# Cross-attention phase: slot schedule of the key-scan units, and the order of the maximum-combining step on the vector engine

A Trainium2 kernel in raw Bass, reviewed for correctness before it was run.

## The reference

~~~python
import numpy as np
import jax
import jax.numpy as jnp
def _softmax(x, axis=-1):
    return jax.nn.softmax(x, axis=axis)
def _gelu(x):
    return jax.nn.gelu(x, approximate=True)
def _silu(x):
    return jax.nn.silu(x)
def _sigmoid(x):
    return jax.nn.sigmoid(x)
def _layernorm(x, axis=-1, eps=1e-05):
    m = jnp.mean(x, axis=axis, keepdims=True)
    v = jnp.var(x, axis=axis, keepdims=True)
    return (x - m) / jnp.sqrt(v + eps)
def _scatter_add(tgt, idx, src, axis=0):
    return tgt.at[idx].add(src)
def _segment_sum(src, seg, n):
    return jax.ops.segment_sum(src, seg, n)
kernel_name = 'mk_xattn_seq_d2_seqx_r8_dc13a5'
def setup_inputs(seed: int=0):
    np.random.seed(seed)
    _w = jnp.asarray
    def _rec_inputs():
        import jax
        import jax.numpy as jnp
        _rk = jax.random.key(seed)
        x = -0.0001951 + 1 * jax.random.normal(jax.random.fold_in(_rk, 1), (32, 56, 128), jnp.float32)
        _lenS = 56 - jax.random.randint(jax.random.fold_in(_rk, 7), (32,), 0, max(1, 56 // 4) + 1, jnp.int32)
        _lenS2 = 1500 - jax.random.randint(jax.random.fold_in(_rk, 8), (32,), 0, max(1, 1500 // 4) + 1, jnp.int32)
        _ctx_1024P = jax.random.normal(jax.random.fold_in(_rk, 11), (32, 16, 128), jnp.float32)
        _ctx_1024c = jax.random.dirichlet(jax.random.fold_in(_rk, 511), 0.3 * jnp.ones((16,), jnp.float32), (32, 1500))
        _ctx_1024t = jnp.einsum('bsk,bkd->bsd', _ctx_1024c, _ctx_1024P)
        _ctx_1024t = _ctx_1024t * jax.lax.rsqrt(jnp.mean(jnp.square(_ctx_1024t)) + 1e-12) * 0.953939
        ctx_1024 = -4.82715e-05 + 0.999928 * (_ctx_1024t + 0.3 * jax.random.normal(jax.random.fold_in(_rk, 611), (32, 1500, 128), jnp.float32))
        _validS = jnp.arange(56)[None, :] < _lenS[:, None]
        _validS2 = jnp.arange(1500)[None, :] < _lenS2[:, None]
        _causal = jnp.tril(jnp.ones((56, 56), dtype=bool))
        mask_BxS_bf0 = jnp.logical_not(jnp.ones((32, 56), dtype=bool))
        return (x, ctx_1024, mask_BxS_bf0)
    x, ctx_1024, mask_BxS_bf0 = _rec_inputs()
    def _L0_xattn_setup():
        import jax, jax.numpy as jnp
        import numpy as np
        B, T, J, C, H = (16, 56, 56, 128, 16)
        HD = C // H
        NEG_INF = float('-inf')
        def _layernorm(x, g, b, eps=1e-05):
            mu = jnp.mean(x, axis=-1, keepdims=True)
            var = jnp.var(x, axis=-1, keepdims=True)
            return (x - mu) * jax.lax.rsqrt(var + eps) * g + b
        def _heads(x):
            Bv, S, _ = x.shape
            return x.reshape(Bv, S, H, HD).transpose(0, 2, 1, 3)
        def _merge(x):
            Bv, _, S, _ = x.shape
            return x.transpose(0, 2, 1, 3).reshape(Bv, S, C)
        def _forward(tgt, src, sa_wqkv, sa_wproj, sa_bproj, ed_wkv, ed_wq, ed_wproj, ed_bproj, ff_w1, ff_b1, ff_w2, ff_b2, ln1_g, ln1_b, ln2_g, ln2_b, ln3_g, ln3_b, tgt_padding_mask):
            scale = C ** (-0.5)
            x = _layernorm(tgt, ln1_g, ln1_b)
            qkv = x @ sa_wqkv
            q, k, v = (_heads(t) for t in jnp.split(qkv, 3, axis=-1))
            wei = jnp.einsum('bhtd,bhsd->bhts', q, k) * scale
            causal = jnp.tril(jnp.ones((T, T), bool))
            wei = jnp.where(causal[None, None], wei, NEG_INF)
            wei = jnp.where(tgt_padding_mask[:, None, None, :], NEG_INF, wei)
            wei = jax.nn.softmax(wei, axis=-1)
            sa_out = _merge(jnp.einsum('bhts,bhsd->bhtd', wei, v)) @ sa_wproj + sa_bproj
            result = tgt + sa_out
            xq = _layernorm(result, ln2_g, ln2_b)
            xs = _layernorm(src, ln2_g, ln2_b)
            kv = xs @ ed_wkv
            k2, v2 = (_heads(t) for t in jnp.split(kv, 2, axis=-1))
            q2 = _heads(xq @ ed_wq)
            wei2 = jnp.einsum('bhtd,bhjd->bhtj', q2, k2) * scale
            wei2 = jax.nn.softmax(wei2, axis=-1)
            ed_out = _merge(jnp.einsum('bhtj,bhjd->bhtd', wei2, v2)) @ ed_wproj + ed_bproj
            result = result + ed_out
            h = jax.nn.relu(_layernorm(tgt, ln3_g, ln3_b) @ ff_w1 + ff_b1)
            result = result + (h @ ff_w2 + ff_b2)
            return result
        key = jax.random.key(seed)
        ks = jax.random.split(key, 16)
        s = 0.02
        return {'tgt': jax.random.normal(ks[0], (B, T, C), jnp.float32), 'src': jax.random.normal(ks[1], (B, J, C), jnp.float32), 'sa_wqkv': jax.random.normal(ks[2], (C, 3 * C), jnp.float32) * s, 'sa_wproj': jax.random.normal(ks[3], (C, C), jnp.float32) * s, 'sa_bproj': jnp.zeros((C,), jnp.float32), 'ed_wkv': jax.random.normal(ks[4], (C, 2 * C), jnp.float32) * s, 'ed_wq': jax.random.normal(ks[5], (C, C), jnp.float32) * s, 'ed_wproj': jax.random.normal(ks[6], (C, C), jnp.float32) * s, 'ed_bproj': jnp.zeros((C,), jnp.float32), 'ff_w1': jax.random.normal(ks[7], (C, 4 * C), jnp.float32) * s, 'ff_b1': jnp.zeros((4 * C,), jnp.float32), 'ff_w2': jax.random.normal(ks[8], (4 * C, C), jnp.float32) * s, 'ff_b2': jnp.zeros((C,), jnp.float32), 'ln1_g': jnp.ones((C,), jnp.float32), 'ln1_b': jnp.zeros((C,), jnp.float32), 'ln2_g': jnp.ones((C,), jnp.float32), 'ln2_b': jnp.zeros((C,), jnp.float32), 'ln3_g': jnp.ones((C,), jnp.float32), 'ln3_b': jnp.zeros((C,), jnp.float32), 'tgt_padding_mask': jnp.zeros((B, T), bool)}
    _L0_xattn_all = _L0_xattn_setup()
    _L0_xattn_in = {k: v for k, v in _L0_xattn_all.items() if k in ('sa_wqkv', 'sa_wproj', 'sa_bproj', 'ed_wkv', 'ed_wq', 'ed_wproj', 'ed_bproj', 'ff_w1', 'ff_b1', 'ff_w2', 'ff_b2', 'ln1_g', 'ln1_b', 'ln2_g', 'ln2_b', 'ln3_g', 'ln3_b')}
    del _L0_xattn_all
    def _L1_xattn_setup():
        import jax, jax.numpy as jnp
        import numpy as np
        B, N, DIM = (2, 256, 128)
        HEADS, DH = (16, 64)
        SEG = 64
        NPM = 16
        NM = 16
        DFF = int(DIM * 4 * 2 / 3)
        EPS = 1.1920929e-07
        def rms_norm(x, w):
            return x * jax.lax.rsqrt(jnp.mean(x * x, axis=-1, keepdims=True) + EPS) * w
        key = jax.random.key(seed)
        ks = jax.random.split(key, 10)
        p = lambda i, shape: jax.random.normal(ks[i], shape, jnp.float32) * 0.02
        return {'x': jax.random.normal(ks[0], (B, N, DIM), jnp.float32), 'mem_out': jax.random.normal(ks[1], (B, N, DIM), jnp.float32), 'attn_norm_w': jnp.ones((DIM,), jnp.float32), 'to_qkv_w': p(2, (DIM, 3 * HEADS * DH)), 'to_out_w': p(3, (HEADS * DH, DIM)), 'persist_mem': jax.random.normal(ks[4], (HEADS, NPM, DH), jnp.float32), 'mem_pool_norm_w': jnp.ones((DIM,), jnp.float32), 'to_mem_tokens_w': p(5, (DIM, DIM)), 'ff_norm_w': jnp.ones((DIM,), jnp.float32), 'ff_w1': p(6, (DIM, 2 * DFF)), 'ff_b1': jnp.zeros((2 * DFF,), jnp.float32), 'ff_w2': p(7, (DFF, DIM)), 'ff_b2': jnp.zeros((DIM,), jnp.float32)}
    _L1_xattn_all = _L1_xattn_setup()
    _L1_xattn_in = {k: v for k, v in _L1_xattn_all.items() if k in ('attn_norm_w', 'to_qkv_w', 'to_out_w', 'persist_mem', 'mem_pool_norm_w', 'to_mem_tokens_w', 'ff_norm_w', 'ff_w1', 'ff_b1', 'ff_w2', 'ff_b2')}
    del _L1_xattn_all
    return {'x': x, 'ctx_1024': ctx_1024, 'mask_BxS_bf0': mask_BxS_bf0, 'L0_xattn_sa_wqkv': _L0_xattn_in['sa_wqkv'], 'L0_xattn_sa_wproj': _L0_xattn_in['sa_wproj'], 'L0_xattn_sa_bproj': _L0_xattn_in['sa_bproj'], 'L0_xattn_ed_wkv': _L0_xattn_in['ed_wkv'], 'L0_xattn_ed_wq': _L0_xattn_in['ed_wq'], 'L0_xattn_ed_wproj': _L0_xattn_in['ed_wproj'], 'L0_xattn_ed_bproj': _L0_xattn_in['ed_bproj'], 'L0_xattn_ff_w1': _L0_xattn_in['ff_w1'], 'L0_xattn_ff_b1': _L0_xattn_in['ff_b1'], 'L0_xattn_ff_w2': _L0_xattn_in['ff_w2'], 'L0_xattn_ff_b2': _L0_xattn_in['ff_b2'], 'L0_xattn_ln1_g': _L0_xattn_in['ln1_g'], 'L0_xattn_ln1_b': _L0_xattn_in['ln1_b'], 'L0_xattn_ln2_g': _L0_xattn_in['ln2_g'], 'L0_xattn_ln2_b': _L0_xattn_in['ln2_b'], 'L0_xattn_ln3_g': _L0_xattn_in['ln3_g'], 'L0_xattn_ln3_b': _L0_xattn_in['ln3_b'], 'L1_xattn_attn_norm_w': _L1_xattn_in['attn_norm_w'], 'L1_xattn_to_qkv_w': _L1_xattn_in['to_qkv_w'], 'L1_xattn_to_out_w': _L1_xattn_in['to_out_w'], 'L1_xattn_persist_mem': _L1_xattn_in['persist_mem'], 'L1_xattn_mem_pool_norm_w': _L1_xattn_in['mem_pool_norm_w'], 'L1_xattn_to_mem_tokens_w': _L1_xattn_in['to_mem_tokens_w'], 'L1_xattn_ff_norm_w': _L1_xattn_in['ff_norm_w'], 'L1_xattn_ff_w1': _L1_xattn_in['ff_w1'], 'L1_xattn_ff_b1': _L1_xattn_in['ff_b1'], 'L1_xattn_ff_w2': _L1_xattn_in['ff_w2'], 'L1_xattn_ff_b2': _L1_xattn_in['ff_b2']}
def reference(x, ctx_1024, mask_BxS_bf0, L0_xattn_sa_wqkv, L0_xattn_sa_wproj, L0_xattn_sa_bproj, L0_xattn_ed_wkv, L0_xattn_ed_wq, L0_xattn_ed_wproj, L0_xattn_ed_bproj, L0_xattn_ff_w1, L0_xattn_ff_b1, L0_xattn_ff_w2, L0_xattn_ff_b2, L0_xattn_ln1_g, L0_xattn_ln1_b, L0_xattn_ln2_g, L0_xattn_ln2_b, L0_xattn_ln3_g, L0_xattn_ln3_b, L1_xattn_attn_norm_w, L1_xattn_to_qkv_w, L1_xattn_to_out_w, L1_xattn_persist_mem, L1_xattn_mem_pool_norm_w, L1_xattn_to_mem_tokens_w, L1_xattn_ff_norm_w, L1_xattn_ff_w1, L1_xattn_ff_b1, L1_xattn_ff_w2, L1_xattn_ff_b2):
    import jax
    import jax.numpy as jnp
    def _L0_xattn_ref(tgt, src, sa_wqkv, sa_wproj, sa_bproj, ed_wkv, ed_wq, ed_wproj, ed_bproj, ff_w1, ff_b1, ff_w2, ff_b2, ln1_g, ln1_b, ln2_g, ln2_b, ln3_g, ln3_b, tgt_padding_mask):
        import jax, jax.numpy as jnp
        import numpy as np
        B, T, J, C, H = (16, 56, 56, 128, 16)
        HD = C // H
        NEG_INF = float('-inf')
        def _layernorm(x, g, b, eps=1e-05):
            mu = jnp.mean(x, axis=-1, keepdims=True)
            var = jnp.var(x, axis=-1, keepdims=True)
            return (x - mu) * jax.lax.rsqrt(var + eps) * g + b
        def _heads(x):
            Bv, S, _ = x.shape
            return x.reshape(Bv, S, H, HD).transpose(0, 2, 1, 3)
        def _merge(x):
            Bv, _, S, _ = x.shape
            return x.transpose(0, 2, 1, 3).reshape(Bv, S, C)
        def _forward(tgt, src, sa_wqkv, sa_wproj, sa_bproj, ed_wkv, ed_wq, ed_wproj, ed_bproj, ff_w1, ff_b1, ff_w2, ff_b2, ln1_g, ln1_b, ln2_g, ln2_b, ln3_g, ln3_b, tgt_padding_mask):
            scale = C ** (-0.5)
            x = _layernorm(tgt, ln1_g, ln1_b)
            qkv = x @ sa_wqkv
            q, k, v = (_heads(t) for t in jnp.split(qkv, 3, axis=-1))
            wei = jnp.einsum('bhtd,bhsd->bhts', q, k) * scale
            causal = jnp.tril(jnp.ones((T, T), bool))
            wei = jnp.where(causal[None, None], wei, NEG_INF)
            wei = jnp.where(tgt_padding_mask[:, None, None, :], NEG_INF, wei)
            wei = jax.nn.softmax(wei, axis=-1)
            sa_out = _merge(jnp.einsum('bhts,bhsd->bhtd', wei, v)) @ sa_wproj + sa_bproj
            result = tgt + sa_out
            xq = _layernorm(result, ln2_g, ln2_b)
            xs = _layernorm(src, ln2_g, ln2_b)
            kv = xs @ ed_wkv
            k2, v2 = (_heads(t) for t in jnp.split(kv, 2, axis=-1))
            q2 = _heads(xq @ ed_wq)
            wei2 = jnp.einsum('bhtd,bhjd->bhtj', q2, k2) * scale
            wei2 = jax.nn.softmax(wei2, axis=-1)
            ed_out = _merge(jnp.einsum('bhtj,bhjd->bhtd', wei2, v2)) @ ed_wproj + ed_bproj
            result = result + ed_out
            h = jax.nn.relu(_layernorm(tgt, ln3_g, ln3_b) @ ff_w1 + ff_b1)
            result = result + (h @ ff_w2 + ff_b2)
            return result
        return _forward(tgt, src, sa_wqkv, sa_wproj, sa_bproj, ed_wkv, ed_wq, ed_wproj, ed_bproj, ff_w1, ff_b1, ff_w2, ff_b2, ln1_g, ln1_b, ln2_g, ln2_b, ln3_g, ln3_b, tgt_padding_mask)
    def _L1_xattn_ref(x, mem_out, attn_norm_w, to_qkv_w, to_out_w, persist_mem, mem_pool_norm_w, to_mem_tokens_w, ff_norm_w, ff_w1, ff_b1, ff_w2, ff_b2):
        import jax, jax.numpy as jnp
        import numpy as np
        B, N, DIM = (2, 256, 128)
        HEADS, DH = (16, 64)
        SEG = 64
        NPM = 16
        NM = 16
        DFF = int(DIM * 4 * 2 / 3)
        EPS = 1.1920929e-07
        def rms_norm(x, w):
            return x * jax.lax.rsqrt(jnp.mean(x * x, axis=-1, keepdims=True) + EPS) * w
        b, n, _ = x.shape
        split_heads = lambda t: t.reshape(b, -1, HEADS, DH).transpose(0, 2, 1, 3)
        pooled = rms_norm(mem_out.mean(axis=1), mem_pool_norm_w)
        mem_tok = jnp.broadcast_to((pooled @ to_mem_tokens_w)[:, None, :], (b, NM, DIM))
        _, k_c, v_c = jnp.split(mem_tok @ to_qkv_w, 3, axis=-1)
        k_extra, v_extra = (split_heads(k_c), split_heads(v_c))
        xn = rms_norm(x, attn_norm_w)
        q, k, v = jnp.split(xn @ to_qkv_w, 3, axis=-1)
        q, k, v = (split_heads(q), split_heads(k), split_heads(v))
        pos = jnp.arange(n)
        inv = 1.0 / 10000.0 ** (jnp.arange(0, DH, 2, dtype=jnp.float32) / DH)
        ang = jnp.repeat(pos[:, None].astype(jnp.float32) * inv[None, :], 2, axis=-1)
        cos, sin = (jnp.cos(ang), jnp.sin(ang))
        def rope(t):
            z = t.reshape(t.shape[:-1] + (-1, 2))
            rh = jnp.stack([-z[..., 1], z[..., 0]], axis=-1).reshape(t.shape)
            return t * cos + rh * sin
        q, k = (rope(q), rope(k))
        pm = jnp.broadcast_to(persist_mem[None], (b, HEADS, NPM, DH))
        kf = jnp.concatenate([k_extra, pm, k], axis=2)
        vf = jnp.concatenate([v_extra, pm, v], axis=2)
        P = NPM + NM
        ki = jnp.arange(kf.shape[2])[None, :]
        qi = pos[:, None]
        causal = qi >= ki - P
        seg = qi // SEG == (ki - P) // SEG
        mask = causal & seg | (ki < P)
        scores = jnp.einsum('bhid,bhjd->bhij', q, kf) * DH ** (-0.5)
        scores = jnp.where(mask[None, None], scores, -1e+30)
        probs = jax.nn.softmax(scores, axis=-1)
        o = jnp.einsum('bhij,bhjd->bhid', probs, vf)
        attn_out = o.transpose(0, 2, 1, 3).reshape(b, n, HEADS * DH) @ to_out_w
        x = x + attn_out
        h = rms_norm(x, ff_norm_w) @ ff_w1 + ff_b1
        a, g = jnp.split(h, 2, axis=-1)
        x = x + jax.nn.silu(g) * a @ ff_w2 + ff_b2
        return x
    x = _L0_xattn_ref(x, ctx_1024, L0_xattn_sa_wqkv, L0_xattn_sa_wproj, L0_xattn_sa_bproj, L0_xattn_ed_wkv, L0_xattn_ed_wq, L0_xattn_ed_wproj, L0_xattn_ed_bproj, L0_xattn_ff_w1, L0_xattn_ff_b1, L0_xattn_ff_w2, L0_xattn_ff_b2, L0_xattn_ln1_g, L0_xattn_ln1_b, L0_xattn_ln2_g, L0_xattn_ln2_b, L0_xattn_ln3_g, L0_xattn_ln3_b, mask_BxS_bf0)
    x = _L1_xattn_ref(x, ctx_1024, L1_xattn_attn_norm_w, L1_xattn_to_qkv_w, L1_xattn_to_out_w, L1_xattn_persist_mem, L1_xattn_mem_pool_norm_w, L1_xattn_to_mem_tokens_w, L1_xattn_ff_norm_w, L1_xattn_ff_w1, L1_xattn_ff_b1, L1_xattn_ff_w2, L1_xattn_ff_b2)
    return x
_drawn_inputs = setup_inputs
def setup_inputs(seed=0):
    import zlib
    import numpy as np
    out = dict(_drawn_inputs(seed))
    spreads = {'L0_xattn_sa_bproj': (0.0, 0.1),
     'L0_xattn_ed_bproj': (0.0, 0.1),
     'L0_xattn_ff_b1': (0.0, 0.1),
     'L0_xattn_ff_b2': (0.0, 0.1),
     'L0_xattn_ln1_g': (1.0, 0.6),
     'L0_xattn_ln1_b': (0.0, 0.8),
     'L0_xattn_ln2_g': (1.0, 0.6),
     'L0_xattn_ln2_b': (0.0, 0.8),
     'L0_xattn_ln3_g': (1.0, 0.6),
     'L0_xattn_ln3_b': (0.0, 0.8),
     'L1_xattn_attn_norm_w': (1.0, 0.6),
     'L1_xattn_mem_pool_norm_w': (1.0, 0.6),
     'L1_xattn_ff_norm_w': (1.0, 0.6),
     'L1_xattn_ff_b1': (0.0, 0.8),
     'L1_xattn_ff_b2': (0.0, 0.1)}
    factors = {'L0_xattn_sa_wqkv': 3.559,
     'L0_xattn_sa_wproj': 3.525,
     'L0_xattn_ed_wq': 200.0,
     'L1_xattn_to_mem_tokens_w': 5.988,
     'L1_xattn_ff_w1': 4.641,
     'L1_xattn_ff_w2': 4.566}
    for name, (base, spread) in spreads.items():
        noise = np.random.default_rng([zlib.crc32(name.encode()), seed]).standard_normal(out[name].shape)
        drawn = base * np.exp(spread * noise) if base else spread * noise
        out[name] = jnp.asarray(drawn.astype(out[name].dtype))
    for name, factor in factors.items():
        out[name] = (out[name] * factor).astype(out[name].dtype)
    return out
~~~

## The kernel before

This version passed the check below.

Parts that the change does not touch are left out, as marked.

~~~python
from contextlib import ExitStack
import numpy as np
import concourse.bass as bass
from concourse import mybir
F32 = mybir.dt.float32
F16 = mybir.dt.float16
BF16 = mybir.dt.bfloat16
I32 = mybir.dt.int32
ALU = mybir.AluOpType
ACT = mybir.ActivationFunctionType
AX = mybir.AxisListType
B, T, C = 32, 56, 128
J = 1500
H0, D0 = 16, 8
H1, D1 = 16, 64
NPAIR = B // 2
TP = 64
KT, KP = 12, 125
KEY = 128
JP = KT * KEY
FF0 = 512
U = 4
DFF, DFFP = 341, 384
PREFIX, NM = 32, 16
# ... lines 25 to 47 left out
CONST_WIDTH = 128 + 16 + 2 + 2 + 64 + NK1 + 64 + 64 + 1
def program(nc, dram):
    ctx = ExitStack()
    with ctx:
        def sb(name, shape, dt=F32):
            return ctx.enter_context(nc.sbuf_tensor(name + "_sb", shape, dt))
        def sem(name):
            return ctx.enter_context(nc.semaphore(name))
        ps_a = ctx.enter_context(nc.psum_tensor("ps_a", [128, 1024], F32))
        ps_b = ctx.enter_context(nc.psum_tensor("ps_b", [128, 1024], F32))
        ps_c = ctx.enter_context(nc.psum_tensor("ps_c", [128, 1024], F32))
        ps_d = ctx.enter_context(nc.psum_tensor("ps_d", [128, 1024], F32))
# ... lines 60 to 75 left out
        NJ = H1 // 2
# ... lines 77 to 88 left out
        def sbe(name, shape, dt=F32):
            return early.enter_context(nc.sbuf_tensor(name + "_sb", shape, dt))
# ... lines 91 to 100 left out
        def sbm(name, shape, dt=F32):
            return self_only.enter_context(nc.sbuf_tensor(name + "_sb", shape, dt))
# ... lines 103 to 141 left out
        per = dict(context_in=16, sums_ready=1, pool_done=1, pooled=1, st_ready=1, stats_ready=1, z_ready=3, t_done=3, xs_ready=3,
                   k_done=3, khigh_ready=3, klow_ready=3, keys_in=144, v_done=3, values_ready=3,
                   scan_done=12, best_ready=12, neg_ready=1, neg_t_done=1,
                   shift_ready=1, shift_in=32, scores_done=12, probs_ready=12, pv_done=12, o_read=1,
                   o_t_done=1, o_rows_ready=1, o_rows_t_done=1, on_ready=1)
        Q = {n: context_in if n == "context_in" else [sem(f"cross_{n}{r}") for r in range(3)] if n.endswith("_in") else sem("cross_" + n) for n in per}
        ln_chain, sum_chain, cleared = sem("ln_chain"), sem("sum_chain"), sem("cleared")
        NLN = 9
# ... lines 150 to 180 left out
        with self_only, ExitStack() as p1:
            def sb1(name, shape, dt=F32):
                return p1.enter_context(nc.sbuf_tensor(name + "_sb", shape, dt))
# ... lines 184 to 206 left out
            NIT = NPAIR // U
# ... lines 208 to 211 left out
            S = {n: sem("self_" + n) for n in names}
            A = {n: sem("rows_" + n) for n in ("z_ready", "zt_done", "xn3_ready", "xn1_ready", "r1_ready", "z2_ready", "z2t_done",
                                               "xq_ready", "q2_done", "q_high", "q_high_out", "q_low_out")}
            dve1, ln_rows = sem("dve1"), sem("ln_rows")
            NL = U + 2 + 2 + 1
# ... lines 217 to 220 left out
            with nc.Block() as block:
# ... lines 222 to 420 left out
                                                    ALU.subtract).then_inc(S["s0_ready"], 1)
                    pool.wait_ge(context_in[0], 16)
                    context_sums(pool, 0, 0)
                    pool.wait_ge(Q["st_ready"], 1)
                    pool.wait_ge(cleared, 2)
                    context_deviation(pool, 0)
                    pool.wait_ge(Q["stats_ready"], 1)
                    pool.wait_ge(Q["sums_ready"], 1)
                    context_normed(0)
                @block.vector
                def _(ve):
                    link, _ = chain(ve, ln_rows, 0, 0)
                    def layernorm(out, x, done):
                        for n in range(NPAIR):
                            ins = nc.vector.bn_stats(stats[:, n, :], x[:, n, :])
                        link(ins)
                        for n in range(NPAIR):
                            ins = nc.vector.bn_aggr(meanvar[:, n, :], stats[:, n, :])
                        link(ins)
                        rsqrt(ve, link, rstd[:], meanvar[:, :, 1], newton[:], EPS0)
                        for n in range(NPAIR):
                            ins = nc.vector.tensor_scalar(out[:, n, :], x[:, n, :], meanvar[:, n, 0:1], rstd[:, n:n + 1],
                                                          ALU.subtract, ALU.mult)
                            if n % U == U - 1:
                                ins.then_inc(A[done], 1)
                    ve.wait_ge(x_loaded, 48)
                    layernorm(z, x_all, "z_ready")
                    ve.wait_ge(loaded, n_loads)
                    for q in range(NIT):
                        ve.wait_ge(A["xn3_ready"], q + 1)
                        nc.vector.tensor_scalar(xn[:, q, 0, :], banks[q], cols[:, 0:1], cols[:, 1:2], ALU.mult,
                                                ALU.add).then_inc(A["xn1_ready"], 1)
                    link(nc.vector.tensor_tensor(b_rest[:], rows0[:, 1, :], rows0[:, 2, :], ALU.add))
                    link(nc.vector.tensor_copy(mask0[:], pad_word))
                    link(nc.vector.tensor_scalar(mask0[:], mask0[:], -1e30, None, ALU.mult))
                    link(nc.vector.tensor_tensor(mask0[:], mask0[:],
                                                 causal0.unsqueeze(1).broadcast_to([128, NPAIR, TP]), ALU.add))
                    ve.sem_inc(S["down_read"], 1)
                    with ve.Fori(0, NIT) as i:
                        wait = waiter1(ve, i)
                        link, ends = chain(ve, dve1, i * NL, NL)
                        x4 = x_all[:].rearrange("p (i u) c -> p i u c", u=U)[:, i, :, :]
                        r4 = r1[:].rearrange("p (i u) c -> p i u c", u=U)[:, i, :, :]
                        wait("k0_ready")
                        for u in (0, 1):
                            for b2 in range(2):
                                ins = nc.vector.tensor_tensor(
                                    k_wide[u][:, b2, :, :],
                                    k0[:, 128 * u + 64 * b2:128 * u + 64 * b2 + 64].unsqueeze(1).broadcast_to([128, H0, TP]),
                                    own_head.unsqueeze(2).broadcast_to([128, H0, TP]), ALU.mult)
                            ins.then_inc(S["k_ready"], 1)
                        wait("v_done")
                        nc.vector.tensor_tensor(v_wide[:].rearrange("p n c h d -> p (n c) h d"),
                                                ps_d[:, :].rearrange("p (n h d) -> p n h d", h=2, d=D0),
                                                own_half.unsqueeze(1).unsqueeze(3).broadcast_to([128, 16 * U, 2, D0]),
                                                ALU.mult).then_inc(S["v_ready"], 1)
                        for u in range(U):
                            wait("s0_done", u + 1)
                            link(nc.vector.tensor_tensor(s0[u][:], (ps_a, ps_c)[u % 2][:, :].rearrange("p (h s) -> p h s", h=H0),
                                                         mask0[:].rearrange("p (i u) s -> p i u s", u=U)[:, i, u, :].unsqueeze(1).broadcast_to([128, H0, TP]), ALU.add))
                            nc.vector.reduce_max(s_max[:, u, :], s0[u][:], AX.X).then_inc(S["s0_max"], 1)
                        for u in range(U):
                            wait("e0_ready", u + 1)
                            ins = nc.vector.reduce_sum(s_sum[:, u, :], s0[u][:], AX.X)
                        link(ins)
                        link(nc.vector.reciprocal(s_sum[:], s_sum[:]))
                        link(nc.vector.tensor_tensor(r4, x4, rows0[:, 0, :].unsqueeze(1).broadcast_to([128, U, C]), ALU.add))
                        link(nc.vector.tensor_tensor(x4, r4, b_rest[:].unsqueeze(1).broadcast_to([128, U, C]), ALU.add))
                        wait("down_done")
                        nc.vector.tensor_tensor(x4, banks[6].rearrange("p (u c) -> p u c", u=U), x4, ALU.add
                                                ).then_inc(S["down_read"], 1)
                        wait("o0_done")
                        nc.vector.tensor_tensor(o0[:].rearrange("p (n d) -> p n d", d=D0),
                                                banks[0].rearrange("p (n d) -> p n d", d=D0),
                                                s_sum[:].rearrange("p u h -> p (u h)").unsqueeze(2).broadcast_to([128, U * H0, D0]),
                                                ALU.mult).then_inc(S["o0_ready"], 1)
                        wait("sa_done")
                        ve.wait_ge(S["down_read"], i + 2)
                        nc.vector.tensor_tensor(r4, banks[3].rearrange("p (u c) -> p u c", u=U), r4, ALU.add)
                        link(nc.vector.tensor_tensor(x4, banks[3].rearrange("p (u c) -> p u c", u=U), x4, ALU.add))
                        ends()
                    ve.sem_inc(A["r1_ready"], 1)
                    link, _ = chain(ve, ln_rows, 17, 0)
                    layernorm(z, r1, "z2_ready")
                    ve.wait_ge(context_in[0], 16)
                    for k in range(KT):
                        ins = nc.vector.bn_stats(st[:, k, :], context[0][:, k, :])
                    ins.then_inc(Q["st_ready"], 1)
                    for q in range(NIT):
                        ve.wait_ge(A["q_high"], q + 1)
                        link(nc.vector.scalar_tensor_tensor(q_halves[:, q, 1, :], banks[4 + q], float(C) ** -0.5, q_halves[:, q, 0, :],
                                                            ALU.mult, ALU.subtract))
                        nc.vector.tensor_tensor(q_split[:, 2 * U * q:2 * U * q + 2 * U, 1, :].rearrange("p b (h t) -> p b h t", h=2),
                                                q_halves[:, q, 1, :].rearrange("p (b t) -> p b t", t=TP)[:, :, 0:T].unsqueeze(2).broadcast_to([128, 2 * U, 2, T]),
                                                own_in_pair.unsqueeze(1).unsqueeze(3).broadcast_to([128, 2 * U, 2, T]),
                                                ALU.mult).then_inc(A["q_low_out"], 1)
        with ExitStack() as p2:
            def sb2(name, shape, dt=F32):
                return p2.enter_context(nc.sbuf_tensor(name + "_sb", shape, dt))
            GROUPS, GN = 4, 2 * T
            UNITS = {**{q: q + 2 for q in range(9)}, 10: 0, 11: 1, 9: 11}
            AHEAD = (10, 11)
            COMBINE, NEG, SHIFT = 9, 9, 10
            KEYS, VALUES = (1, 2, 3), (4, 5, 6)
            TURN = (9, 10, 11)
            STATS, SUM = (4, 5, 6, 7), 11
            O_TURN, O_BACK = 0, 7
            PARTS = 4
            W = H0 * T
            NQ = 4
            keys = [sb2(f"keys{r}", [128, GROUPS, JP], F16) for r in range(3)]
            queries = [sb2(f"queries{r}", [128, GROUPS, NQ, GN], F16) for r in range(2)]
            values = [sb2(f"values{r}", [KEY, KT, 8, 32]) for r in range(3)]
            xs_t = sb2("xs_t", [128, JP])
            k_split = sb2("k_split", [128, 2, J], F16)
            tops = sb2("tops", [2 * T, 2, GROUPS, 3])
            probs = [sb2(f"probs{r}", [KEY, W]) for r in range(2)]
            neg_max = sb2("neg_max", [2 * T, 8])
            shift = sb2("shift", [8, 2, 2 * T], F16)
            o_wide = sb2("o_wide", [128, 4 * T])
            o_rec = sb2("o_rec", [T, 16])
            o_rows = sb2("o_rows", [T, C])
            keys_filled = sem("keys_filled")
            o_chain = sem("o_chain")
            m_chain = sem("m_chain")
            ring = [ps_c[:, 0:512], ps_c[:, 512:1024]]
            o_bank = ps_d[:, 0:4 * T]
            misc = ps_d[:, 512:1024]
            def halves(ps):
                return ps.rearrange("p (e n) -> p e n", e=2)[:, :, 0:448]
            def steps(emit):
                for b in range(-5, B + 1):
                    emit(b, b % 3, lambda d, b=b: 0 <= b + d < B)
            def landed(n, d, r):
                return Q[n][(r + d) % 3]
            def waiter(eng, b, r):
                def wait(n, d, k):
                    if n.endswith("_in"):
                        if k == 0:
                            d, k = d - 1, per[n]
                        if b + d >= 0:
                            eng.wait_ge(landed(n, d, r), (b + d) // 3 * per[n] + k)
                    elif (b + d) * per[n] + k > 0:
                        eng.wait_ge(Q[n], (b + d) * per[n] + k)
                return wait
            def queries_of(b, e, g):
                return queries[b // NQ % 2][64 * e:64 * e + 64, g, b % NQ, :]
            with nc.Block() as block:
                @block.gpsimd
                def _(pool):
                    def clear():
                        n = 2
                        for r in range(3):
                            for where, value in ((values[r][:, :, :, 17:32], 0.0), (values[r][:, 0:KT - 1, :, 16:17], 1.0)):
                                pool.wait_ge(cleared, n)
                                nc.gpsimd.memset(where, value).then_inc(cleared, 1)
                                n += 1
                            pool.wait_ge(cleared, n)
                            nc.gpsimd.tensor_copy(values[r][:, KT - 1, :, 16:17], valid.unsqueeze(1).broadcast_to([KEY, 8, 1])
                                                  ).then_inc(cleared, 1)
                            n += 1
                            pool.wait_ge(cleared, n)
                            nc.gpsimd.memset(keys[r][:, :, J:JP], 0.0).then_inc(cleared, 1)
                            n += 1
                    def emit(b, r, has):
                        wait = waiter(pool, b, r)
                        if has(3) and b + 3 > 0:
                            wait("st_ready", 3, 1)
                            wait("z_ready", 2, 3)
                            context_deviation(pool, b + 3)
                            wait("stats_ready", 3, 1)
                            wait("sums_ready", 3, 1)
                            alone(pool)
                            context_normed(r)
                        if has(4) and b + 4 > 0:
                            wait("context_in", 4, 16)
                            wait("pool_done", 4, 0)
                            alone(pool)
                            context_sums(pool, b + 4, (r + 1) % 3)
                        if b == -5:
                            nc.gpsimd.memset(xs_t[:, J:JP], 0.0).then_inc(cleared, 1)
                        if b == -4:
                            clear()
                    steps(emit)
                @block.sync
                def _(sp):
                    for r in range(3):
                        sp.dma_start(keys[r][3:128:PARTS, :, 0:J], dram["ones"]).then_inc(keys_filled, 16)
                    def load_queries(n):
                        for part, half in ((0, 0), (1, 1), (2, 0)):
                            sp.dma_start(queries[n % 2][part:128:PARTS, :, :, :],
                                         q_split[:, NQ * n:NQ * n + NQ, half, :]).then_inc(queries_in[n % 2], 16)
                        sp.dma_start(queries[n % 2][3:128:PARTS, :, :, :], dram["zeros"]).then_inc(queries_in[n % 2], 16)
                    def emit(b, r, has):
                        wait = waiter(sp, b, r)
                        r2 = (r + 2) % 3
                        if has(5) and b + 5 >= 3:
                            wait("t_done", 2, 3)
                            load_context(sp, b + 5, (r + 5) % 3)
                        wait("scores_done", 0, 0)
                        if b % NQ == 0 and has(NQ):
                            load_queries(b // NQ + 1)
# ... lines 623 to 635 left out
                def _(pe):
# ... lines 637 to 655 left out
                    def emit(b, r, has):
                        wait = waiter(pe, b, r)
                        r2 = (r + 2) % 3
                        def scan(n, d):
                            if n == 0:
                                wait("keys_in", d, 144)
                                pe.wait_ge(queries_in[(b + d) // NQ % 2], ((b + d) // NQ // 2 + 1) * 64)
                                if b + d == 0:
                                    pe.wait_ge(keys_filled, 48)
                            wait("best_ready", d, n)
                            g, u = n // 3, n % 3
                            for e in range(2):
# ... lines 668 to 671 left out
                        for s in range(KT):
                            d = 2 if s in AHEAD else 1
                            if has(2) and s in KEYS:
                                u = KEYS.index(s)
# ... lines 676 to 681 left out
                            if has(d):
                                scan(UNITS[s], d)
                            if s > 0 and has(0):
                                wait("probs_ready", 0, s)
# ... lines 686 to 710 left out
                                if u < 2:
                                    wait("values_ready", 2, u + 2)
                                else:
                                    wait("xs_ready", 3, 1)
                                for k in range(4):
                                    last = nc.tensor.transpose(ring[u % 2][:, KP * k:KP * k + KP],
                                                               context[r][:, 4 * u + k, :], ident[0:KP, 0:KP])
                                last.then_inc(Q["t_done"], 1)
                            if has(-1) and s == O_TURN:
                                wait("o_read", -1, 1)
                                if has(0):
                                    wait("shift_ready", 0, 1)
                                else:
                                    wait("on_ready", -2, 1)
                                if has(3):
                                    wait("pooled", 3, 1)
                                alone(pe)
                                for e in range(4):
                                    last = nc.tensor.transpose(misc[0:T, 128 * e:128 * e + 128],
                                                               o_wide[:, T * e:T * e + T], ident)
                                last.then_inc(Q["o_t_done"], 1)
                            if has(-1) and s == O_BACK:
                                wait("o_rows_ready", -1, 1)
                                alone(pe)
                                nc.tensor.transpose(misc[:, 0:T], o_rows[:], ident[0:T, 0:T]).then_inc(Q["o_rows_t_done"], 1)
                            if has(1) and s == NEG:
                                wait("neg_ready", 1, 1)
                                if has(-1):
                                    wait("on_ready", -1, 1)
                                else:
                                    wait("pooled", 3, 1)
                                nc.tensor.transpose(misc[0:8, 0:2 * T], neg_max[:], ident[0:2 * T, 0:2 * T]).then_inc(Q["neg_t_done"], 1)
                            if has(4) and s == SUM:
                                wait("sums_ready", 4, 1)
                                wait("pooled", 3, 1)
                                if has(1):
                                    wait("shift_ready", 1, 1)
                                nc.tensor.matmul(misc[:, 0:1], sums[:, 0, :], ones[:], start=True, stop=True
                                                 ).then_inc(Q["pool_done"], 1)
                    steps(emit)
                @block.scalar
                def _(act):
                    def emit(b, r, has):
                        wait = waiter(act, b, r)
                        r2 = (r + 2) % 3
                        for s in range(KT):
                            if has(2) and s in KEYS:
                                u = KEYS.index(s)
                                wait("k_done", 2, u + 1)
                                wait("keys_in", 2, 0)
                                nc.scalar.copy(k_split[:, 0, 500 * u:500 * u + 500], ring[u % 2][:, 0:500]
                                               ).then_inc(Q["khigh_ready"], 1)
                            if s > 0 and has(0):
                                wait("scores_done", 0, s + 1)
                                wait("pv_done", 0, s - 1)
                                nc.scalar.activation(probs[s % 2][:].rearrange("p (e n) -> p e n", e=2),
                                                     halves(ps_a[:, :]), ACT.Exp).then_inc(Q["probs_ready"], 1)
                            if s == 0 and has(-1):
                                wait("pv_done", -1, KT)
                                nc.scalar.copy(o_wide[:], o_bank).then_inc(Q["o_read"], 1)
                            if has(4) and s == SUM:
                                wait("pool_done", 4, 1)
                                nc.scalar.copy(pool_all[:, b + 4:b + 5], misc[:, 0:1]).then_inc(Q["pooled"], 1)
                            if s == 0 and has(0):
                                wait("scores_done", 0, s + 1)
                                wait("pv_done", 0, s - 1)
                                nc.scalar.activation(probs[s % 2][:].rearrange("p (e n) -> p e n", e=2),
                                                     halves(ps_a[:, :]), ACT.Exp).then_inc(Q["probs_ready"], 1)
                            if has(2) and s in VALUES:
                                u = VALUES.index(s)
                                wait("v_done", 2, u + 1)
                                wait("pv_done", -1, KT)
                                nc.scalar.copy(values[r2][:, 4 * u:4 * u + 4, :, 0:16],
                                               ring[1 - u % 2].rearrange("p (k g n) -> p k g n", k=4, g=8)
                                               ).then_inc(Q["values_ready"], 1)
                            if has(3) and s in TURN:
                                u = TURN.index(s)
                                wait("t_done", 3, u + 1)
                                wait("v_done", 2, u + 1)
                                nc.scalar.activation(xs_t[:, 500 * u:500 * u + 500], ring[u % 2][:, 0:500], ACT.Identity,
                                                     bias=cols[:, 3:4], scale=cols[:, 2:3]).then_inc(Q["xs_ready"], 1)
                    steps(emit)
                @block.vector
                def _(ve):
                    def emit(b, r, has):
                        wait = waiter(ve, b, r)
                        o_link, _ = chain(ve, o_chain, b - 1, 1)
                        m_link, _ = chain(ve, m_chain, b + 1, 1)
                        def keep_best(n, d):
                            wait("scan_done", d, n + 1)
                            nc.vector.tensor_reduce(tops[:, :, n // 3, n % 3],
                                                    ps_b[0:2 * T, :].rearrange("p (e n) -> p e n", e=2)[:, :, 0:500],
                                                    axis=AX.X, op=ALU.max, negate=True).then_inc(Q["best_ready"], 1)
                        for s in range(KT):
                            if has(1) and s == SHIFT:
                                wait("neg_t_done", 1, 1)
                                wait("shift_in", 1, 0)
                                m_link(nc.vector.tensor_copy(shift[:, 0, :], misc[0:8, 0:2 * T]))
                                nc.vector.tensor_tensor(shift[:, 1, :], misc[0:8, 0:2 * T], shift[:, 0, :],
                                                        ALU.subtract).then_inc(Q["shift_ready"], 1)
                            d = 2 if s in AHEAD else 1
                            if has(d):
                                keep_best(UNITS[s], d)
                            if has(1) and s == COMBINE:
                                wait("best_ready", 1, 12)
                                nc.vector.tensor_reduce(neg_max[:], tops[:].rearrange("p e g u -> p (e g) u"), axis=AX.X, op=ALU.min).then_inc(Q["neg_ready"], 1)
                            if has(-1) and s == O_TURN:
                                wait("o_t_done", -1, 1)
                                t4 = misc[0:T, :].rearrange("p (e h q r) -> p e h q r", e=2, h=2, q=4)
                                rec = o_rec[:].rearrange("p (e h q) -> p e h q", e=2, h=2)
                                o_link(nc.vector.reciprocal(o_rec[:], misc[0:T, :].rearrange("p (n r) -> p n r", r=32)[:, :, 16]))
                                rows = o_rows[:].rearrange("p (e q h d) -> p e q h d", e=2, q=4, h=2)
                                for h in range(2):
                                    ins = nc.vector.tensor_tensor(rows[:, :, :, h, :], t4[:, :, h, :, 8 * h:8 * h + 8],
                                                                  rec[:, :, h, :].unsqueeze(3).broadcast_to([T, 2, 4, 8]),
                                                                  ALU.mult)
                                ins.then_inc(Q["o_rows_ready"], 1)
                            if has(-1) and s == O_BACK:
                                wait("o_rows_t_done", -1, 1)
                                nc.vector.tensor_copy(on_all[:, b - 1, 0:T], misc[:, 0:T]).then_inc(Q["on_ready"], 1)
                            if has(2) and s in KEYS:
                                u = KEYS.index(s)
                                wait("khigh_ready", 2, u + 1)
                                wait("keys_in", 2, 0)
                                nc.vector.tensor_tensor(k_split[:, 1, 500 * u:500 * u + 500], ring[u % 2][:, 0:500],
                                                        k_split[:, 0, 500 * u:500 * u + 500], ALU.subtract
                                                        ).then_inc(Q["klow_ready"], 1)
                            if has(4) and s in STATS and b + 4 > 0:
                                u = STATS.index(s)
                                if u == 0:
                                    wait("context_in", 4, 16)
                                    wait("stats_ready", 3, 1)
                                for k in range(3 * u, 3 * u + 3):
                                    ins = nc.vector.bn_stats(st[:, k, :], context[(r + 1) % 3][:, k, :])
                                if u == 3:
                                    ins.then_inc(Q["st_ready"], 1)
                    steps(emit)
        early.close()
        with ExitStack() as p3:
            def sb3(name, shape, dt=F32):
                return p3.enter_context(nc.sbuf_tensor(name + "_sb", shape, dt))
            NB = 2 * U
            NIT = NPAIR // U
            NKM = TP + NM
            SC = 4 * NK1
            half_gate_b = sb3("half_gate_b", [128, 3])
            ident16 = sb3("ident16", [128, 128], BF16)
            causal16 = sb3("causal16", [128, 4, NK1], BF16)
            mem_rows = sb3("mem_rows", [B, C])
            mem_cols = sb3("mem_cols", [128, B])
            mem_t = sb3("mem_t", [128, B])
            mem_k = sb3("mem_k", [128, NJ, B])
            st_all = sb3("st_all", [128, NPAIR + 1, 6])
            mv_all = sb3("mv_all", [128, NPAIR + 1, 2])
            ms_all = sb3("ms_all", [128, 3, NPAIR + 1])
            xm = sb3("xm", [128, B, NKM])
            xm_now = sb3("xm_now", [128, NB, NKM])
            st1 = sb3("st1", [128, U, 6])
            mv1 = sb3("mv1", [128, U, 2])
            ms1 = sb3("ms1", [128, 3, U])
            h = sb3("h", [128, U, C])
            normed = sb3("normed", [128, U, C])
            NTURN = 4
            turn_a = [sb3(f"turn_a{n}", [128, NB, TP]) for n in range(NTURN)]
            turn_b = [sb3(f"turn_b{n}", [128, NB, TP]) for n in range(NTURN)]
            q1 = sb3("q1", [128, NJ, U * 128])
            normed_all = q1[:, 0:4, :].rearrange("p q (u c) -> p (q u) c", u=U)
            k1 = sb3("k1", [128, NJ, NB, NK1])
            v1 = sb3("v1", [NK1, NB, 1024])
            s1 = [sb3(f"s1_{u}", [128, 16, NK1]) for u in range(U)]
            s1_max = sb3("s1_max", [128, U, 16])
            s1_sum = sb3("s1_sum", [128, U, 16])
            e1_t = [sb3(f"e1_t{n}", [NK1, 16, 128]) for n in range(2)]
            o1_t = [sb3(f"o1_t{n}", [128, NJ, 128]) for n in range(2)]
            h_t = sb3("h_t", [128, U * 128])
            gate_e = sb3("gate_e", [128, 3, U * 128])
            y = sb3("y", [128, U, C])
            per3 = dict(turn_done=16, turn_read=16, sines=16, rotated=16, v_done=2 * NB, v_ready=2 * NB, s_done=2 * U,
                        s_read=U, s_top=U, s_copied=U, s_shifted=U, e_ready=U, sum_ready=U, e_normal=U, et_done=2 * U,
                        et_ready=2 * U, o_done=2 * U, o_ready=2 * U, up_done=3, gate_tanh=3, up_ready=3,
                        out_done=U)
            names = ["xm_ready", "h_ready", "hn_ready", "ht_done", "ht_ready", "down_done", "y_ready", *per3]
            R = {n: sem("segment_" + n) for n in names}
            stored = sem("stored")
            loaded_v = sem("loaded_v")
            persist_ready = sem("persist_ready")
            tail_chain, main_chain = sem("tail_chain"), sem("main_chain")
            mem_pe, mem_dve = sem("mem_pe"), sem("mem_dve")
            head_pe, head_act, head_dve = sem("head_pe"), sem("head_act"), sem("head_dve")
            NTAIL, NMAIN = 2 + 2 + 11 + 3 * 2 + 1, 1 + U + U
            UP_AT, HT_AT, DOWN_AT = (4, 8, 12), 3, 15
            def waiter3(eng, i):
                def wait(n, k=1, d=0):
                    value = (i + d) * per3.get(n, 1) + k
                    if not isinstance(value, int) or value > 0:
                        eng.wait_ge(R[n], value)
                return wait
            def slice_of(n):
                return n // 4 % 2, n % 4 + 4 * (n // 8)
            def scores1(u):
                return (ps_a, ps_b)[u % 2][:, :].rearrange("p (r n) -> p r n", r=2)[:, :, 0:SC].rearrange(
                    "p r (j k) -> p r j k", j=4)
            def s1_view(u, half):
                return s1[u][:, 8 * half:8 * half + 8, :].rearrange("p (r j) k -> p r j k", r=2)
            def top1(u, half):
                return s1_max[:, u, 8 * half:8 * half + 8].rearrange("p (r j) -> p r j", r=2)
# ... lines 917 to 921 left out
            with nc.Block() as block:
# ... lines 923 to 1178 left out
                def _(ve):
# ... lines 1180 to 1218 left out
                    def emit(i, mlp, attention):
# ... lines 1220 to 1280 left out
                        def total(u):
                            wait("e_ready", u + 1)
                            link(nc.vector.reduce_sum(s1_sum[:, u, :], s1[u][:], AX.X))
                            nc.vector.reciprocal(s1_sum[:, u, :], s1_sum[:, u, :]).then_inc(R["sum_ready"], 1)
                        for u in range(U):
                            wait("s_done", u + 1)
                            link(nc.vector.reduce_max(top1(u, 0), scores1(u), AX.X))
                            nc.vector.tensor_tensor(s1_view(u, 0), scores1(u),
                                                    top1(u, 0).unsqueeze(3).broadcast_to([128, 2, 4, NK1]),
                                                    ALU.subtract).then_inc(R["s_read"], 1)
                        for u in range(U):
                            wait("s_done", U + u + 1)
                            nc.vector.reduce_max(top1(u, 1), scores1(u), AX.X).then_inc(R["s_top"], 1)
                            if u >= 2:
                                total(u - 2)
# ... lines 1296 to 1303 left out
INPUTS = {
# ... lines 1305 to 1351 left out
def kernel(**inputs):
# ... lines 1353 to 1356 left out
    dram = {n: nc.dram_tensor(f"in_{n}", a.shape, mybir.dt.from_np(a.dtype), kind="ExternalInput").ap()
            for n, a in arrays.items()}
    dram["out"] = nc.dram_tensor("out", (B, T, C), F32, kind="ExternalOutput").ap()
# ... lines 1360 to 1363 left out
~~~

## The change

The change starts each batch's scan three slots ahead instead of two. Units 0, 1 and 2 of the next batch run in slots 9, 10 and 11, and units 3 to 11 run in slots 0 to 8 of the following step. All twelve partial maxima are then ready one slot earlier, so the combine in slot 9 no longer waits for a scan unit in its own slot. The combine moves ahead of `keep_best`, so it takes the finished batch's maxima out of `tops` before the next batch's first unit is stored there.

~~~diff
--- before.py
+++ after.py
@@ -517,10 +517,10 @@
         with ExitStack() as p2:
             def sb2(name, shape, dt=F32):
                 return p2.enter_context(nc.sbuf_tensor(name + "_sb", shape, dt))
             GROUPS, GN = 4, 2 * T
-            UNITS = {**{q: q + 2 for q in range(9)}, 10: 0, 11: 1, 9: 11}
-            AHEAD = (10, 11)
+            UNITS = {**{q: q + 3 for q in range(9)}, 9: 0, 10: 1, 11: 2}
+            AHEAD = (9, 10, 11)
             COMBINE, NEG, SHIFT = 9, 9, 10
             KEYS, VALUES = (1, 2, 3), (4, 5, 6)
             TURN = (9, 10, 11)
             STATS, SUM = (4, 5, 6, 7), 11
@@ -807,14 +807,14 @@
                                 wait("shift_in", 1, 0)
                                 m_link(nc.vector.tensor_copy(shift[:, 0, :], misc[0:8, 0:2 * T]))
                                 nc.vector.tensor_tensor(shift[:, 1, :], misc[0:8, 0:2 * T], shift[:, 0, :],
                                                         ALU.subtract).then_inc(Q["shift_ready"], 1)
+                            if has(1) and s == COMBINE:
+                                wait("best_ready", 1, 12)
+                                nc.vector.tensor_reduce(neg_max[:], tops[:].rearrange("p e g u -> p (e g) u"), axis=AX.X, op=ALU.min).then_inc(Q["neg_ready"], 1)
                             d = 2 if s in AHEAD else 1
                             if has(d):
                                 keep_best(UNITS[s], d)
-                            if has(1) and s == COMBINE:
-                                wait("best_ready", 1, 12)
-                                nc.vector.tensor_reduce(neg_max[:], tops[:].rearrange("p e g u -> p (e g) u"), axis=AX.X, op=ALU.min).then_inc(Q["neg_ready"], 1)
                             if has(-1) and s == O_TURN:
                                 wait("o_t_done", -1, 1)
                                 t4 = misc[0:T, :].rearrange("p (e h q r) -> p e h q r", e=2, h=2, q=4)
                                 rec = o_rec[:].rearrange("p (e h q) -> p e h q", e=2, h=2)
~~~

## The check

The check is the build for the chip, then a run in the instruction-level simulator with its race detector on. The run must end, and the outputs must be finite and agree with the reference within bounds. The ways it can end:

A. it passes
B. a data race: two accesses to the same memory (SBUF, PSUM or DRAM) that nothing orders, a PSUM bank conflict among them
C. a semaphore race: a wait that different increments can meet, or an increment or clear that is not ordered with a wait and can change what the wait sees
D. deadlock or hang: instructions wait on each other for ever, whether the build finds the cycle, the simulator stops, or the run times out
E. NaN or inf turns up in an output or on the way
F. wrong values: finite, but they differ from the reference by more than the check allows
G. a read of memory that was never written or still holds another tile's data, or an access out of bounds
H. the build refuses the kernel: no space, an operand or instruction that the hardware rules do not allow, or a check of the builder such as low-precision accumulation
I. the chip stops the program with an error

## The review, before the run

**Unit map.** `{q: q + 3 for q in range(9)}` covers units 3 to 11, and slots 9, 10 and 11 cover units 0, 1 and 2. Each batch runs 0, 1, 2 with d=2 and then 3 to 11 with d=1 in the next step. That makes twelve `scan_done` and twelve `best_ready` per batch, in increasing order. PE and the vector engine use the same table and the same `d`. At b=-2 units 0 to 2 of batch 0 run, and at b=B-2 slots 9 to 11 are skipped by `has(2)`. Safe.

**`ps_b`.** PE writes it after `wait("best_ready", d, n)`, and the vector engine reads it after `wait("scan_done", d, n + 1)`. For n=0, `(b+2)*12` is every `best_ready` through batch b+1. Safe.

**Keys and queries.** `scan(0, 2)` moves from slot 10 to slot 9. Its keys come from slots 1 to 3 and are guarded by `wait("keys_in", d, 144)`. Queries are loaded at multiples of four, at least two steps before a d=2 scan needs them. `queries_in` still expects 64 per load. `keys_filled` is still awaited at `b + d == 0`. Safe.

**Deadlock.** PE in slot 9 runs `scan(0, 2)` and then the NEG transpose, which waits for `neg_ready`. The vector engine issues the combine before `keep_best(0, 2)`, so that wait is met. The combine's `wait("best_ready", 1, 12)` is met by unit 11 in slot 8. SHIFT in slot 10 waits for `neg_t_done` from PE slot 9.

A cycle would need the sync queue to wait for `shift_ready` of b+1 before sending the keys of b+2. Those lines are not shown. Keys are made in slots 1 to 3 and the shift in slot 10, so keys first is the likely order.

**`tops`, the least trusted place.** It is one buffer, `[2 * T, 2, GROUPS, 3]`, with no rotation over batches. The combine reads all of it, and `keep_best(0, 2)` writes `tops[:, :, 0, 0]`.

Before the change, the combine ran in slot 9 and unit 0 was stored in slot 10, behind SHIFT's `wait("neg_t_done", 1, 1)`. PE raises that semaphore only after waiting for `neg_ready`, so the combine had completed before the overwrite.

Now the write follows the combine in the same slot. Its only wait is `scan_done` at `(b+2)*12 + 1`. PE reaches that after `best_ready` at `(b+2)*12`, which is unit 11's store. `neg_ready` is not in that chain, because PE waits for it after `scan(0, 2)`. No semaphore therefore says that the combine has finished reading when the write begins. Only vector queue order remains, from b=-1 through b=B-3.

Queue order keeps the values right when execution is in order. The question is whether the race detector accepts a write after a read on one engine without a wait. The Trainium skill's VectorE page shows that consecutive vector instructions do not fence each other for a read after a write, but it does not settle this case.

The kernel itself hints that the pair counts. Before `context_deviation`, the Pool queue waits for `z_ready` of the previous batch, which `context_normed` in that same queue appears to raise. It also waits for `sums_ready` before `context_normed`. Both look like same-engine write-after-read guards. The visible vector code shows no unguarded pair of this kind. A `wait("neg_ready", 1, 1)` before the slot-9 `keep_best` would restore the lost order.

**`neg_max`, `shift`, `misc`.** NEG still waits for `on_ready` or `pooled`. The next combine comes after SHIFT has waited for `neg_t_done`. No new PSUM sharing appears. Safe.

**Shapes, numerics, space.** No allocation, operand or dtype changes. The combine still sees twelve finished maxima for each of the two halves. Safe.

Chances: A 0.41, B 0.50, C 0.01, D 0.04, E 0.005, F 0.02, G 0.005, H 0.005, I 0.005.

Forecast: B

## The result

The version failed with a data race.

~~~text
RaceCondition: Single-core race (core 0)
WRITE(tops_sb) without proper synchronization with prior op READ(tops_sb) which is DVE instruction #297, but this WRITE is only synchronized with DVE instructions through #296.
Prior Instruction I-15384 : DVE TensorReduce wait:S[cross_best_ready]>=12 out=[dt.float32@neg_max_sb_set:[[8, 112], [1, 8]]] in=[dt.float32@tops_sb_set:[[24, 112], [3, 8], [1, 3]]] op=AluOpType.min axis=AxisListType.X  update:S[cross_neg_ready]++1
Current Instruction I-15386 : DVE TensorReduce wait:S[cross_scan_done]>=13 out=[dt.float32@tops_sb_set:[[24, 112], [12, 2]]] in=[dt.float32@ps_b_set:[[1024, 112], [512, 2], [1, 500]]] op=AluOpType.max axis=AxisListType.X negate=True  update:S[cross_best_ready]++1
~~~

## The repair

A later version passed the same check. Against the failing version:

~~~diff
--- before.py
+++ after.py
@@ -527,19 +527,19 @@
             O_TURN, O_BACK = 0, 7
             PARTS = 4
             W = H0 * T
             NQ = 4
             keys = [sb2(f"keys{r}", [128, GROUPS, JP], F16) for r in range(3)]
             queries = [sb2(f"queries{r}", [128, GROUPS, NQ, GN], F16) for r in range(2)]
             values = [sb2(f"values{r}", [KEY, KT, 8, 32]) for r in range(3)]
             xs_t = sb2("xs_t", [128, JP])
             k_split = sb2("k_split", [128, 2, J], F16)
-            tops = sb2("tops", [2 * T, 2, GROUPS, 3])
+            tops = [sb2(f"tops{n}", [2 * T, 2, GROUPS, 3]) for n in range(2)]
             probs = [sb2(f"probs{r}", [KEY, W]) for r in range(2)]
             neg_max = sb2("neg_max", [2 * T, 8])
             shift = sb2("shift", [8, 2, 2 * T], F16)
             o_wide = sb2("o_wide", [128, 4 * T])
             o_rec = sb2("o_rec", [T, 16])
             o_rows = sb2("o_rows", [T, C])
             keys_filled = sem("keys_filled")
             o_chain = sem("o_chain")
             m_chain = sem("m_chain")
@@ -792,31 +792,31 @@
                     steps(emit)
                 @block.vector
                 def _(ve):
                     def emit(b, r, has):
                         wait = waiter(ve, b, r)
                         o_link, _ = chain(ve, o_chain, b - 1, 1)
                         m_link, _ = chain(ve, m_chain, b + 1, 1)
                         def keep_best(n, d):
                             wait("scan_done", d, n + 1)
-                            nc.vector.tensor_reduce(tops[:, :, n // 3, n % 3],
+                            nc.vector.tensor_reduce(tops[(b + d) % 2][:, :, n // 3, n % 3],
                                                     ps_b[0:2 * T, :].rearrange("p (e n) -> p e n", e=2)[:, :, 0:500],
                                                     axis=AX.X, op=ALU.max, negate=True).then_inc(Q["best_ready"], 1)
                         for s in range(KT):
                             if has(1) and s == SHIFT:
                                 wait("neg_t_done", 1, 1)
                                 wait("shift_in", 1, 0)
                                 m_link(nc.vector.tensor_copy(shift[:, 0, :], misc[0:8, 0:2 * T]))
                                 nc.vector.tensor_tensor(shift[:, 1, :], misc[0:8, 0:2 * T], shift[:, 0, :],
                                                         ALU.subtract).then_inc(Q["shift_ready"], 1)
                             if has(1) and s == COMBINE:
                                 wait("best_ready", 1, 12)
-                                nc.vector.tensor_reduce(neg_max[:], tops[:].rearrange("p e g u -> p (e g) u"), axis=AX.X, op=ALU.min).then_inc(Q["neg_ready"], 1)
+                                nc.vector.tensor_reduce(neg_max[:], tops[(b + 1) % 2][:].rearrange("p e g u -> p (e g) u"), axis=AX.X, op=ALU.min).then_inc(Q["neg_ready"], 1)
                             d = 2 if s in AHEAD else 1
                             if has(d):
                                 keep_best(UNITS[s], d)
                             if has(-1) and s == O_TURN:
                                 wait("o_t_done", -1, 1)
                                 t4 = misc[0:T, :].rearrange("p (e h q r) -> p e h q r", e=2, h=2, q=4)
                                 rec = o_rec[:].rearrange("p (e h q) -> p e h q", e=2, h=2)
                                 o_link(nc.vector.reciprocal(o_rec[:], misc[0:T, :].rearrange("p (n r) -> p n r", r=32)[:, :, 16]))
                                 rows = o_rows[:].rearrange("p (e q h d) -> p e q h d", e=2, q=4, h=2)
~~~

## Which parts matter

Each of these was run through the same check:

- only the part of the repair at lines 801 to 801 (from `nc.vector.tensor_reduce(tops[:, :, n // 3, n % 3],`) of the failing version: was refused by the build ("IndexError: too many indices for AP: access pattern is 3-dimensional, but 4 were indexed /   line 847, in _: steps(emit) /   line 553, in steps: emit(b, b % 3, lambda d, b=b: 0 <= b + d < B)")
- only the part of the repair at lines 813 to 813 (from `nc.vector.tensor_reduce(neg_max[:], tops[:].rearrange("p e g u -> p (e`) of the failing version: was refused by the build ("ValueError: Input dims and shape must have the same length. input_dims = [["p"], ["e"], ["g"], ["u"]], input_shape = [2, 4, 3] /   line 793, in program: @block.vector /   line 847, in _: steps(emit)")
- the repair without its part at lines 536 to 536 (from `tops = sb2("tops", [2 * T, 2, GROUPS, 3])`) of the failing version: was refused by the build ("IndexError: too many indices for AP: access pattern is 3-dimensional, but 4 were indexed /   line 847, in _: steps(emit) /   line 553, in steps: emit(b, b % 3, lambda d, b=b: 0 <= b + d < B)")

## Why

The fault is a write after a read on `tops`, both on the vector engine, with no semaphore between the two. `tops` was one buffer for all batches. In slot 9 the new order issues the combine, which reads all of `tops`, and then `keep_best(UNITS[s], d)` with `UNITS[9] = 0` and `d = 2`, which writes `tops[:, :, 0, 0]` for the next batch.

The numbers in the message fix the trip. The combine waits for `best_ready` at `(b + 1) * 12 + 12`, and the message shows 12, so b is -1 and the combine belongs to batch 0. The write waits for `scan_done` at `(b + 2) * 12 + 1`, and the message shows 13, so it stores unit 0 of batch 1 at the same step. This is the first step where both exist, because at b=-2 the combine is skipped by `has(1)`.

The wait for 13 does not cover the combine. PE runs `scan(0, 2)` in slot 9 after `wait("best_ready", d, n)`, which is `best_ready` at least 12. The twelfth increment comes from unit 11 of batch 0, stored in slot 8. At b=-1 that store is the vector instruction just before the combine in code order, which fits "only synchronized with DVE instructions through #296" with the combine as #297. PE does wait for `neg_ready`, but in the NEG block, which stands after the scan call in the same slot.

Before the change unit 0 sat in slot 10. At least two paths then put it after the combine. The vector engine passed `wait("neg_t_done", 1, 1)` in the SHIFT block first. PE had also waited for `neg_ready` in slot 9 before scanning in slot 10. Moving unit 0 to slot 9 left both behind. Units 1 and 2, in slots 10 and 11, still follow the SHIFT wait.

The repair makes `tops` a list of two buffers. `keep_best` writes `tops[(b + d) % 2]` and the combine reads `tops[(b + 1) % 2]`, so in slot 9 the write goes to `tops[b % 2]`, a different buffer. The buffer that the combine reads is next written by unit 0 of batch b+3, in slot 9 of step b+1. By then SHIFT in step b has waited for `neg_t_done`, which follows `neg_ready`. The overlap is gone and the later reuse is ordered, so this is a cure and not a silenced check.

All three edited lines form one edit. The runs of parts show only that: each indexed use without the list is refused by the build, and so is the repair without its list line. They do not test the two uses against each other, and no part reached the race detector. The repair leaves the `UNITS` and `AHEAD` tables and the place of the moved combine as they were, so that schedule passes the check once the buffers alternate.

A smaller repair would keep one buffer and put `wait("neg_ready", 1, 1)` before the slot-9 `keep_best` (not run). It would make the vector engine wait for its own combine.

The run stopped at this first report, so it does not show whether the values would have been wrong.

## On a chip

Nothing shown settles it. The Trainium skill's VectorE page measures stale reads for a read after a write between consecutive vector instructions, but not this write after a read. From the code, damage looks unlikely: the combine reads 24 values per partition, while the later instruction must wait for a scan and reduce 500 values before its first result. That is a margin of time and not an ordering.

## The review in hindsight

The review named the right buffer, the right pair of instructions and the right letter. The step that decided it was "`neg_ready` is not in that chain, because PE waits for it after `scan(0, 2)`". It followed the only wait on the write back to `best_ready` at `(b+2)*12` and found that it stopped at unit 11's store, which is the boundary the tool reports.

It left open whether the detector accepts queue order alone, and gave a pass 0.41. Its best evidence was the Pool queue's waits on `z_ready` and `sums_ready`, which it read as guards within one engine. That reading pointed the right way.

One omission did not change the outcome. For the earlier order it cited only the SHIFT wait. PE's own program order, NEG in slot 9 and the scan of unit 0 in slot 10, also carried `neg_ready` into `scan_done`.

## What to carry to other kernels

When work moves to an earlier slot, list the waits it used to sit behind, and check for each buffer it writes that some remaining wait still covers the last reader. Here the race detector did not take the queue order of one engine as ordering a write after a read. Follow the writer's semaphore back to the exact instruction it vouches for, since it can stop one short of the reader. Alternating two buffers only moves the reuse later, so check that the next reuse of each buffer lies behind a wait that covers its last reader.
